# A change to a kernel

A Trainium2 kernel in raw Bass. Each change is traced through the code before it is run; then its result is given, and at the end why.

## The inputs

From the reference program:

~~~python
kernel_name = 'mk_dlrm_tower_d1_rec_r8_1dcc26'
~~~

The reference program's inputs, by name, type and shape:

~~~text
dense_ctx: float32 [512, 16]
ids: int32 [512, 32]
tbl_0: float32 [12500, 256]
tbl_1: float32 [1250, 256]
tbl_2: float32 [12500, 256]
tbl_3: float32 [1000, 256]
tbl_4: float32 [12500, 256]
tbl_5: float32 [1250, 256]
tbl_6: float32 [1250, 256]
tbl_7: float32 [1250, 256]
tbl_8: float32 [1250, 256]
tbl_9: float32 [12500, 256]
tbl_10: float32 [12500, 256]
tbl_11: float32 [1250, 256]
tbl_12: float32 [1000, 256]
tbl_13: float32 [1000, 256]
tbl_14: float32 [1250, 256]
tbl_15: float32 [1250, 256]
tbl_16: float32 [12500, 256]
tbl_17: float32 [12500, 256]
tbl_18: float32 [1250, 256]
tbl_19: float32 [1000, 256]
tbl_20: float32 [12500, 256]
tbl_21: float32 [1250, 256]
tbl_22: float32 [1250, 256]
tbl_23: float32 [1250, 256]
tbl_24: float32 [1000, 256]
tbl_25: float32 [1250, 256]
tbl_26: float32 [1250, 256]
tbl_27: float32 [1250, 256]
tbl_28: float32 [1000, 256]
tbl_29: float32 [1000, 256]
tbl_30: float32 [1000, 256]
tbl_31: float32 [1250, 256]
W_top1: float32 [512, 512]
b_top1: float32 [512]
W_top2: float32 [512, 256]
b_top2: float32 [256]
W_top3: float32 [256, 1]
~~~

## The kernel

This version passes the check below.

~~~python
from contextlib import ExitStack
import concourse.bass as bass
import numpy as np
from concourse import mybir
F32 = mybir.dt.float32
I32 = mybir.dt.int32
ALU = mybir.AluOpType
ACT = mybir.ActivationFunctionType
P = 128
B = 512
F = 32
D = 256
KD = D // P
CTX = 16
H1, H2 = 512, 256
KH1, KH2 = H1 // P, H2 // P
J = P // F
HALF = 64
NH = B // HALF
G = HALF // J
PAIRS = G // 2
UNIT = 4
SLOTS = G
XT_SLOTS = 4
Q = 4
MM = F // Q
def halves(engine, half):
    half(0, 0, True, False)
    with engine.Fori(0, (NH - 2) // 2) as turn:
        half(turn * 2 + 1, 1, False, False)
        half(turn * 2 + 2, 0, False, False)
    half(NH - 1, 1, False, True)
def dlrm_tower(nc, table, ids, base, eye, ctx_t, w1z, w1c, b1, w2, b2, w3, y):
    with ExitStack() as stack:
        def sbuf(name, shape, dt=F32):
            return stack.enter_context(nc.sbuf_tensor(name, shape, dt))
        def psum(name, shape):
            return stack.enter_context(nc.psum_tensor(name, shape, F32))
        def sem(name):
            return stack.enter_context(nc.semaphore(name))
        ids_sb = sbuf("ids_sb", [P, B // J], I32)
        base_sb = sbuf("base_sb", [P, B // J], I32)
        row_number = sbuf("row_number", [P, B // J], I32)
        rows = sbuf("rows", [P, SLOTS, D])
        identity = sbuf("identity", [P, P])
        xt = sbuf("xt", [P, XT_SLOTS, 2, KD, P])
        z = sbuf("z", [P, 2, MM, HALF])
        ctx_sb = sbuf("ctx_sb", [CTX, B])
        w1z_sb = sbuf("w1z_sb", [P, MM, H1])
        w1c_sb = sbuf("w1c_sb", [CTX, H1])
        w2_sb = sbuf("w2_sb", [P, KH1, H2])
        w3_sb = sbuf("w3_sb", [P, KH2])
        b1_sb = sbuf("b1_sb", [P, KH1])
        b2_sb = sbuf("b2_sb", [P, KH2])
        h1_sb = sbuf("h1_sb", [P, KH1, HALF])
        h2_sb = sbuf("h2_sb", [P, KH2, HALF])
        y_sb = sbuf("y_sb", [1, B])
        xt_ps = [psum(f"xt_ps{i}", [P, 2, KD, P]) for i in range(2)]
        gram_ps = [psum(f"gram_ps{i}", [P, 2 * UNIT, P]) for i in range(2)]
        h1_ps = psum("h1_ps", [P, 512])
        h2_ps = psum("h2_ps", [P, 512])
        ids_loaded = sem("ids_loaded")
        ctx_loaded = sem("ctx_loaded")
        w1_loaded = sem("w1_loaded")
        w23_loaded = sem("w23_loaded")
        identity_loaded = sem("identity_loaded")
        numbered = sem("numbered")
        rows_landed = [sem(f"rows_landed{i}") for i in range(SLOTS)]
        rows_transposed = sem("rows_transposed")
        xt_ready = [sem("xt_even_ready"), sem("xt_odd_ready")]
        gram_ready = sem("gram_ready")
        z_dve = sem("z_dve")
        z_act = sem("z_act")
        h1_done = sem("h1_done")
        h1_ready = sem("h1_ready")
        h2_done = sem("h2_done")
        h2_ready = sem("h2_ready")
        y_done = sem("y_done")
        y_ready = sem("y_ready")
        y_stored = sem("y_stored")
        block = stack.enter_context(nc.Block())
        @block.sync
        def _(sp):
            sp.dma_start(ids_sb[:], ids).then_inc(ids_loaded, 16)
            sp.dma_start(base_sb[:], base).then_inc(ids_loaded, 16)
            sp.dma_start(identity[:], eye).then_inc(identity_loaded, 16)
            sp.dma_start(ctx_sb[:], ctx_t).then_inc(ctx_loaded, 16)
            sp.dma_start(w1c_sb[:], w1c).then_inc(ctx_loaded, 16)
            sp.dma_start(w1z_sb[:], w1z).then_inc(w1_loaded, 16)
            sp.dma_start(b1_sb[:], b1).then_inc(w23_loaded, 16)
            sp.dma_start(b2_sb[:], b2).then_inc(w23_loaded, 16)
            sp.dma_start(w2_sb[:], w2.rearrange("(k p) n -> p k n", p=P)).then_inc(w23_loaded, 16)
            sp.dma_start(w3_sb[:], w3).then_inc(w23_loaded, 16)
            sp.wait_ge(y_ready, NH)
            sp.dma_start(y.rearrange("b o -> o b"), y_sb[:]).then_inc(y_stored, 16)
            sp.wait_ge(y_stored, 16)
        @block.gpsimd
        def _(pool):
            pool.wait_ge(numbered, 1)
            for n in range(B // J):
                if n >= SLOTS:
                    pool.wait_ge(rows_transposed, n + 1 - SLOTS)
                nc.gpsimd.indirect_dma_start(
                    rows[:, n % SLOTS, :], None, table,
                    bass.IndirectOffsetOnAxis(ap=row_number[:, n:n + 1], axis=0),
                ).then_inc(rows_landed[n % SLOTS], 16)
        def copy_xt(engine, copy, h, i, first):
            if not first or i >= XT_SLOTS:
                engine.wait_ge(gram_ready, h * PAIRS + (i + 1 - XT_SLOTS))
            engine.wait_ge(rows_transposed, h * G + 2 * (i + 1))
            copy(xt[:, i % XT_SLOTS], xt_ps[i % 2][:]).then_inc(xt_ready[i % 2], 1)
        def regroup(engine, copy, quadrants, done, h, parity, u, first):
            engine.wait_ge(gram_ready, h * PAIRS + UNIT * (u + 1))
            if u == 0 and not first:
                engine.wait_ge(h1_done, h - 1)
            zv = z[:, parity].rearrange("p m (g j) -> p m g j", j=J)
            for j in quadrants:
                block_j = gram_ps[u][F * j:F * j + F, :, F * j:F * j + F].rearrange("p g (m q) -> p m g q", q=Q)
                for q in range(Q):
                    last = copy(zv[F * q:F * q + F, :, 2 * UNIT * u:2 * UNIT * (u + 1), j], block_j[:, :, :, q])
            last.then_inc(done, 1)
        @block.vector
        def _(dve):
            copy = nc.vector.tensor_copy
            def relu2(h):
                dve.wait_ge(h2_done, h + 1)
                dve.wait_ge(y_done, h)
                for k in range(KH2):
                    last = nc.vector.tensor_scalar(h2_sb[:, k, :], h2_ps[:, k * HALF:(k + 1) * HALF],
                                                   b2_sb[:, k:k + 1], 0.0, ALU.add, ALU.max)
                last.then_inc(h2_ready, 1)
            def keep_y(h):
                dve.wait_ge(y_done, h + 1)
                copy(y_sb[0:1, bass.ds(h * HALF, HALF)], h2_ps[0:1, KH2 * HALF:(KH2 + 1) * HALF]).then_inc(y_ready, 1)
            def half(h, parity, first, last):
                copy_xt(dve, copy, h, 0, first)
                if not first:
                    regroup(dve, copy, (0, 1), z_dve, h - 1, 1 - parity, 1, False)
                copy_xt(dve, copy, h, 2, first)
                copy_xt(dve, copy, h, 4, first)
                regroup(dve, copy, (0, 1), z_dve, h, parity, 0, first)
                if not first:
                    relu2(h - 1)
                copy_xt(dve, copy, h, 6, first)
                if not first:
                    keep_y(h - 1)
            dve.wait_ge(ids_loaded, 32)
            nc.vector.tensor_tensor(row_number[:], ids_sb[:], base_sb[:], ALU.add).then_inc(numbered, 1)
            dve.wait_ge(w23_loaded, 64)
            halves(nc.vector, half)
            regroup(dve, copy, (0, 1), z_dve, NH - 1, 1, 1, False)
            relu2(NH - 1)
            keep_y(NH - 1)
        @block.scalar
        def _(act):
            copy = nc.scalar.copy
            def relu1(h):
                act.wait_ge(h1_done, h + 1)
                act.wait_ge(h2_done, h)
                for k in range(KH1):
                    last = nc.scalar.activation(h1_sb[:, k, :], h1_ps[:, k * HALF:(k + 1) * HALF], ACT.Relu,
                                                bias=b1_sb[:, k:k + 1])
                last.then_inc(h1_ready, 1)
            def half(h, parity, first, last):
                if not first:
                    regroup(act, copy, (2, 3), z_act, h - 1, 1 - parity, 1, False)
                copy_xt(act, copy, h, 1, first)
                copy_xt(act, copy, h, 3, first)
                if not first:
                    relu1(h - 1)
                regroup(act, copy, (2, 3), z_act, h, parity, 0, first)
                copy_xt(act, copy, h, 5, first)
                copy_xt(act, copy, h, 7, first)
            act.wait_ge(w23_loaded, 64)
            halves(nc.scalar, half)
            regroup(act, copy, (2, 3), z_act, NH - 1, 1, 1, False)
            relu1(NH - 1)
        @block.tensor
        def _(pe):
            def transposes(h, i):
                pe.wait_ge(xt_ready[i % 2], h * (PAIRS // 2) + i // 2)
                for r in range(2):
                    g = 2 * i + r
                    pe.wait_ge(rows_landed[g], (h + 1) * 16)
                    for k in range(KD):
                        last = nc.tensor.transpose(xt_ps[i % 2][:, r, k, :], rows[:, g, k * P:(k + 1) * P], identity[:])
                    last.then_inc(rows_transposed, 1)
            def gram(h, i, first):
                u = i // UNIT
                pe.wait_ge(xt_ready[i % 2], h * (PAIRS // 2) + i // 2 + 1)
                if i % UNIT == 0 and (u or not first):
                    pe.wait_ge(z_dve, h * 2 + (u - 1))
                    pe.wait_ge(z_act, h * 2 + (u - 1))
                for r in range(2):
                    for k in range(KD):
                        x = xt[:, i % XT_SLOTS, r, k, :]
                        last = nc.tensor.matmul(gram_ps[u][:, 2 * (i % UNIT) + r, :], x, x, start=(k == 0),
                                                stop=(k == KD - 1))
                last.then_inc(gram_ready, 1)
            def layer1(h, parity):
                pe.wait_ge(z_dve, h * 2 + 2)
                pe.wait_ge(z_act, h * 2 + 2)
                pe.wait_ge(h1_ready, h)
                for n in range(KH1):
                    out = h1_ps[:, n * HALF:(n + 1) * HALF]
                    nc.tensor.matmul(out, w1c_sb[:, n * P:(n + 1) * P], ctx_sb[:, bass.ds(h * HALF, HALF)],
                                     start=True, stop=False)
                    for m in range(MM):
                        last = nc.tensor.matmul(out, w1z_sb[:, m, n * P:(n + 1) * P], z[:, parity, m, :], start=False,
                                                stop=(m == MM - 1))
                last.then_inc(h1_done, 1)
            def layer2(h):
                pe.wait_ge(h1_ready, h + 1)
                pe.wait_ge(y_ready, h)
                for n in range(KH2):
                    for k in range(KH1):
                        last = nc.tensor.matmul(h2_ps[:, n * HALF:(n + 1) * HALF], w2_sb[:, k, n * P:(n + 1) * P],
                                                h1_sb[:, k, :], start=(k == 0), stop=(k == KH1 - 1))
                last.then_inc(h2_done, 1)
            def layer3(h):
                pe.wait_ge(h2_ready, h + 1)
                for k in range(KH2):
                    last = nc.tensor.matmul(h2_ps[0:1, KH2 * HALF:(KH2 + 1) * HALF], w3_sb[:, k:k + 1], h2_sb[:, k, :],
                                            start=(k == 0), stop=(k == KH2 - 1))
                last.then_inc(y_done, 1)
            def half(h, parity, first, last):
                for i in range(PAIRS):
                    transposes(h, i)
                    if i:
                        gram(h, i - 1, first)
                    elif not first:
                        gram(h - 1, PAIRS - 1, False)
                    if not first:
                        if i == 2:
                            layer1(h - 1, 1 - parity)
                        if i == 4:
                            layer2(h - 1)
                        if i == 6:
                            layer3(h - 1)
            pe.wait_ge(identity_loaded, 16)
            pe.wait_ge(ctx_loaded, 32)
            pe.wait_ge(w1_loaded, 16)
            pe.wait_ge(w23_loaded, 64)
            halves(nc.tensor, half)
            gram(NH - 1, PAIRS - 1, False)
            layer1(NH - 1, 1)
            layer2(NH - 1)
            layer3(NH - 1)
def kernel(**inputs):
    import concourse.bacc as bacc
    from concourse.bass_utils import run_bass_kernel_spmd
    tables = [np.asarray(inputs[f"tbl_{f}"]) for f in range(F)]
    first_row = np.concatenate([[0], np.cumsum([t.shape[0] for t in tables])[:-1]]).astype(np.int32)
    w1 = np.asarray(inputs["W_top1"])
    n, m = np.triu_indices(F, k=1)
    w1z = np.zeros((P, MM, H1), w1.dtype)
    w1z[F * (m % Q) + n, m // Q] = w1[:len(n)]
    arrays = {
        "table": np.concatenate(tables),
        "ids": np.ascontiguousarray(np.asarray(inputs["ids"]).reshape(B // J, P).T),
        "base": np.repeat(np.tile(first_row, J)[:, None], B // J, axis=1),
        "eye": np.eye(P, dtype=np.float32),
        "ctx_t": np.ascontiguousarray(np.asarray(inputs["dense_ctx"]).T),
        "w1z": w1z,
        "w1c": np.ascontiguousarray(w1[len(n):]),
        "b1": np.ascontiguousarray(np.asarray(inputs["b_top1"]).reshape(KH1, P).T),
        "w2": np.asarray(inputs["W_top2"]),
        "b2": np.ascontiguousarray(np.asarray(inputs["b_top2"]).reshape(KH2, P).T),
        "w3": np.ascontiguousarray(np.asarray(inputs["W_top3"]).reshape(KH2, P).T),
    }
    nc = bacc.Bacc("TRN2", target_bir_lowering=False, num_devices=1)
    drams = [nc.dram_tensor(f"in_{name}", a.shape, mybir.dt.from_np(a.dtype), kind="ExternalInput").ap()
             for name, a in arrays.items()]
    y = nc.dram_tensor("out_y", (B, 1), F32, kind="ExternalOutput").ap()
    dlrm_tower(nc, *drams, y)
    result = run_bass_kernel_spmd(nc, [{f"in_{name}": a for name, a in arrays.items()}], core_ids=[0])
    return result.results[0]["out_y"]
~~~

## The check

Each version is built for the chip and then run in the instruction-level simulator with its race detector on. The run must end, and the outputs must be finite and agree with the reference within bounds. A version can fail by a data race, a semaphore race, a deadlock, NaN or inf, wrong values, a read of memory that it has not written, or a refusal by the build. The simulator fills memory that was never written with NaN and refuses most reads of bytes that still belong to an earlier tile.

## Change 1, to the kernel above

~~~diff
--- before.py
+++ after.py
@@ -15,22 +15,26 @@
 H1, H2 = 512, 256
 KH1, KH2 = H1 // P, H2 // P
 J = P // F
-HALF = 64
-NH = B // HALF
-G = HALF // J
+N = 128
+NQ = B // N
+G = N // J
 PAIRS = G // 2
 UNIT = 4
-SLOTS = G
+UNITS = PAIRS // UNIT
+SLOTS = 16
 XT_SLOTS = 4
+S = F // 2
 Q = 4
-MM = F // Q
-def halves(engine, half):
-    half(0, 0, True, False)
-    with engine.Fori(0, (NH - 2) // 2) as turn:
-        half(turn * 2 + 1, 1, False, False)
-        half(turn * 2 + 2, 0, False, False)
-    half(NH - 1, 1, False, True)
-def dlrm_tower(nc, table, ids, base, eye, ctx_t, w1z, w1c, b1, w2, b2, w3, y):
+MM = S // Q
+LANE = np.arange(F)[:, None]
+SLOT = np.arange(S)[None, :]
+TAKES_UPPER = np.where(LANE < S, LANE >= SLOT, LANE - S < SLOT)
+def quarters(engine, quarter):
+    quarter(0, True)
+    with engine.Fori(0, NQ - 2) as turn:
+        quarter(turn + 1, False)
+    quarter(NQ - 1, False)
+def dlrm_tower(nc, table, ids, base, eye, takes_upper, ctx_t, w1z, w1c, b1, w2, b2, w3, y):
     with ExitStack() as stack:
         def sbuf(name, shape, dt=F32):
             return stack.enter_context(nc.sbuf_tensor(name, shape, dt))
@@ -43,8 +47,9 @@
         row_number = sbuf("row_number", [P, B // J], I32)
         rows = sbuf("rows", [P, SLOTS, D])
         identity = sbuf("identity", [P, P])
+        upper_sb = sbuf("upper_sb", [P, S, 2 * UNIT], I32)
         xt = sbuf("xt", [P, XT_SLOTS, 2, KD, P])
-        z = sbuf("z", [P, 2, MM, HALF])
+        z = sbuf("z", [P, MM, N])
         ctx_sb = sbuf("ctx_sb", [CTX, B])
         w1z_sb = sbuf("w1z_sb", [P, MM, H1])
         w1c_sb = sbuf("w1c_sb", [CTX, H1])
@@ -52,25 +57,33 @@
         w3_sb = sbuf("w3_sb", [P, KH2])
         b1_sb = sbuf("b1_sb", [P, KH1])
         b2_sb = sbuf("b2_sb", [P, KH2])
-        h1_sb = sbuf("h1_sb", [P, KH1, HALF])
-        h2_sb = sbuf("h2_sb", [P, KH2, HALF])
+        h1_sb = sbuf("h1_sb", [P, KH1, N])
+        h2_sb = sbuf("h2_sb", [P, KH2, N])
         y_sb = sbuf("y_sb", [1, B])
         xt_ps = [psum(f"xt_ps{i}", [P, 2, KD, P]) for i in range(2)]
         gram_ps = [psum(f"gram_ps{i}", [P, 2 * UNIT, P]) for i in range(2)]
-        h1_ps = psum("h1_ps", [P, 512])
-        h2_ps = psum("h2_ps", [P, 512])
+        mlp_ps = [psum(f"mlp_ps{i}", [P, 4, N]) for i in range(2)]
+        h1_ps = [mlp_ps[k % 2][:, k // 2, :] for k in range(KH1)]
+        h2_ps = [mlp_ps[k % 2][:, 2, :] for k in range(KH2)]
+        y_ps = mlp_ps[0][0:1, 3, :]
         ids_loaded = sem("ids_loaded")
+        base_loaded = sem("base_loaded")
+        identity_loaded = sem("identity_loaded")
+        upper_loaded = sem("upper_loaded")
         ctx_loaded = sem("ctx_loaded")
         w1_loaded = sem("w1_loaded")
-        w23_loaded = sem("w23_loaded")
-        identity_loaded = sem("identity_loaded")
+        b1_loaded = sem("b1_loaded")
+        w2_loaded = sem("w2_loaded")
+        b2_loaded = sem("b2_loaded")
+        w3_loaded = sem("w3_loaded")
         numbered = sem("numbered")
         rows_landed = [sem(f"rows_landed{i}") for i in range(SLOTS)]
         rows_transposed = sem("rows_transposed")
         xt_ready = [sem("xt_even_ready"), sem("xt_odd_ready")]
         gram_ready = sem("gram_ready")
-        z_dve = sem("z_dve")
-        z_act = sem("z_act")
+        z_lower_ready = sem("z_lower_ready")
+        z_lower_seen = sem("z_lower_seen")
+        z_ready = sem("z_ready")
         h1_done = sem("h1_done")
         h1_ready = sem("h1_ready")
         h2_done = sem("h2_done")
@@ -82,16 +95,16 @@
         @block.sync
         def _(sp):
             sp.dma_start(ids_sb[:], ids).then_inc(ids_loaded, 16)
-            sp.dma_start(base_sb[:], base).then_inc(ids_loaded, 16)
             sp.dma_start(identity[:], eye).then_inc(identity_loaded, 16)
+            sp.dma_start(upper_sb[:], takes_upper).then_inc(upper_loaded, 16)
             sp.dma_start(ctx_sb[:], ctx_t).then_inc(ctx_loaded, 16)
             sp.dma_start(w1c_sb[:], w1c).then_inc(ctx_loaded, 16)
             sp.dma_start(w1z_sb[:], w1z).then_inc(w1_loaded, 16)
-            sp.dma_start(b1_sb[:], b1).then_inc(w23_loaded, 16)
-            sp.dma_start(b2_sb[:], b2).then_inc(w23_loaded, 16)
-            sp.dma_start(w2_sb[:], w2.rearrange("(k p) n -> p k n", p=P)).then_inc(w23_loaded, 16)
-            sp.dma_start(w3_sb[:], w3).then_inc(w23_loaded, 16)
-            sp.wait_ge(y_ready, NH)
+            sp.dma_start(b1_sb[:], b1).then_inc(b1_loaded, 16)
+            sp.dma_start(w2_sb[:], w2.rearrange("(k p) n -> p k n", p=P)).then_inc(w2_loaded, 16)
+            sp.dma_start(b2_sb[:], b2).then_inc(b2_loaded, 16)
+            sp.dma_start(w3_sb[:], w3).then_inc(w3_loaded, 16)
+            sp.wait_ge(y_ready, NQ)
             sp.dma_start(y.rearrange("b o -> o b"), y_sb[:]).then_inc(y_stored, 16)
             sp.wait_ge(y_stored, 16)
         @block.gpsimd
@@ -104,165 +117,177 @@
                     rows[:, n % SLOTS, :], None, table,
                     bass.IndirectOffsetOnAxis(ap=row_number[:, n:n + 1], axis=0),
                 ).then_inc(rows_landed[n % SLOTS], 16)
-        def copy_xt(engine, copy, h, i, first):
+        def copy_xt(engine, copy, t, i, first):
             if not first or i >= XT_SLOTS:
-                engine.wait_ge(gram_ready, h * PAIRS + (i + 1 - XT_SLOTS))
-            engine.wait_ge(rows_transposed, h * G + 2 * (i + 1))
+                engine.wait_ge(gram_ready, t * PAIRS + (i + 1 - XT_SLOTS))
+            engine.wait_ge(rows_transposed, t * G + 2 * (i + 1))
             copy(xt[:, i % XT_SLOTS], xt_ps[i % 2][:]).then_inc(xt_ready[i % 2], 1)
-        def regroup(engine, copy, quadrants, done, h, parity, u, first):
-            engine.wait_ge(gram_ready, h * PAIRS + UNIT * (u + 1))
-            if u == 0 and not first:
-                engine.wait_ge(h1_done, h - 1)
-            zv = z[:, parity].rearrange("p m (g j) -> p m g j", j=J)
-            for j in quadrants:
-                block_j = gram_ps[u][F * j:F * j + F, :, F * j:F * j + F].rearrange("p g (m q) -> p m g q", q=Q)
-                for q in range(Q):
-                    last = copy(zv[F * q:F * q + F, :, 2 * UNIT * u:2 * UNIT * (u + 1), j], block_j[:, :, :, q])
-            last.then_inc(done, 1)
+        def regroup_steps(u, j):
+            to = z[:].rearrange("p m (g j) -> p m g j", j=J)
+            dots = gram_ps[u % 2][F * j:F * j + F, :, F * j:F * j + F].rearrange("p g (c m q) -> p c m g q", c=2, q=Q)
+            upper = upper_sb[F * j:F * j + F].rearrange("p (m q) g -> p m q g", q=Q)
+            for q in range(Q):
+                yield (to[F * q:F * q + F, :, 2 * UNIT * u:2 * UNIT * (u + 1), j], dots[:, 0, :, :, q],
+                       dots[:, 1, :, :, q], upper[:, :, q, :])
         @block.vector
         def _(dve):
-            copy = nc.vector.tensor_copy
-            def relu2(h):
-                dve.wait_ge(h2_done, h + 1)
-                dve.wait_ge(y_done, h)
+            def regroup_upper(t, u):
+                dve.wait_ge(upper_loaded, 16)
+                for j in range(J):
+                    dve.wait_ge(z_lower_ready, t * (UNITS * J) + (u * J + j + 1)).then_inc(z_lower_seen, 1)
+                    for z_to, _, upper_dots, upper in regroup_steps(u, j):
+                        last = nc.vector.copy_predicated(z_to, upper, upper_dots)
+                last.then_inc(z_ready, 1)
+            def relu2(t):
+                dve.wait_ge(b2_loaded, 16)
                 for k in range(KH2):
-                    last = nc.vector.tensor_scalar(h2_sb[:, k, :], h2_ps[:, k * HALF:(k + 1) * HALF],
-                                                   b2_sb[:, k:k + 1], 0.0, ALU.add, ALU.max)
-                last.then_inc(h2_ready, 1)
-            def keep_y(h):
-                dve.wait_ge(y_done, h + 1)
-                copy(y_sb[0:1, bass.ds(h * HALF, HALF)], h2_ps[0:1, KH2 * HALF:(KH2 + 1) * HALF]).then_inc(y_ready, 1)
-            def half(h, parity, first, last):
-                copy_xt(dve, copy, h, 0, first)
-                if not first:
-                    regroup(dve, copy, (0, 1), z_dve, h - 1, 1 - parity, 1, False)
-                copy_xt(dve, copy, h, 2, first)
-                copy_xt(dve, copy, h, 4, first)
-                regroup(dve, copy, (0, 1), z_dve, h, parity, 0, first)
-                if not first:
-                    relu2(h - 1)
-                copy_xt(dve, copy, h, 6, first)
-                if not first:
-                    keep_y(h - 1)
-            dve.wait_ge(ids_loaded, 32)
+                    dve.wait_ge(h2_done, t * KH2 + (k + 1))
+                    nc.vector.tensor_scalar(h2_sb[:, k, :], h2_ps[k], b2_sb[:, k:k + 1], 0.0, ALU.add,
+                                            ALU.max).then_inc(h2_ready, 1)
+            def keep_y(t):
+                dve.wait_ge(y_done, t + 1)
+                nc.vector.tensor_copy(y_sb[0:1, bass.ds(t * N, N)], y_ps).then_inc(y_ready, 1)
+            def quarter(t, first):
+                for i in range(0, PAIRS, 2):
+                    copy_xt(dve, nc.vector.tensor_copy, t, i, first)
+                    if i == 0 and not first:
+                        regroup_upper(t - 1, UNITS - 1)
+                    if i and i % UNIT == 0:
+                        regroup_upper(t, i // UNIT - 1)
+                    if i == 4 and not first:
+                        relu2(t - 1)
+                    if i == 6 and not first:
+                        keep_y(t - 1)
+            dve.wait_ge(ids_loaded, 16)
+            dve.wait_ge(base_loaded, 16)
             nc.vector.tensor_tensor(row_number[:], ids_sb[:], base_sb[:], ALU.add).then_inc(numbered, 1)
-            dve.wait_ge(w23_loaded, 64)
-            halves(nc.vector, half)
-            regroup(dve, copy, (0, 1), z_dve, NH - 1, 1, 1, False)
-            relu2(NH - 1)
-            keep_y(NH - 1)
+            quarters(nc.vector, quarter)
+            regroup_upper(NQ - 1, UNITS - 1)
+            relu2(NQ - 1)
+            keep_y(NQ - 1)
         @block.scalar
         def _(act):
-            copy = nc.scalar.copy
-            def relu1(h):
-                act.wait_ge(h1_done, h + 1)
-                act.wait_ge(h2_done, h)
+            def regroup_lower(t, u):
+                act.wait_ge(gram_ready, t * PAIRS + UNIT * (u + 1))
+                for j in range(J):
+                    for z_to, lower_dots, _, _ in regroup_steps(u, j):
+                        last = nc.scalar.copy(z_to, lower_dots)
+                    last.then_inc(z_lower_ready, 1)
+            def relu1(t):
+                act.wait_ge(b1_loaded, 16)
                 for k in range(KH1):
-                    last = nc.scalar.activation(h1_sb[:, k, :], h1_ps[:, k * HALF:(k + 1) * HALF], ACT.Relu,
-                                                bias=b1_sb[:, k:k + 1])
-                last.then_inc(h1_ready, 1)
-            def half(h, parity, first, last):
+                    act.wait_ge(h1_done, t * KH1 + (k + 1))
+                    nc.scalar.activation(h1_sb[:, k, :], h1_ps[k], ACT.Relu,
+                                         bias=b1_sb[:, k:k + 1]).then_inc(h1_ready, 1)
+            def quarter(t, first):
                 if not first:
-                    regroup(act, copy, (2, 3), z_act, h - 1, 1 - parity, 1, False)
-                copy_xt(act, copy, h, 1, first)
-                copy_xt(act, copy, h, 3, first)
-                if not first:
-                    relu1(h - 1)
-                regroup(act, copy, (2, 3), z_act, h, parity, 0, first)
-                copy_xt(act, copy, h, 5, first)
-                copy_xt(act, copy, h, 7, first)
-            act.wait_ge(w23_loaded, 64)
-            halves(nc.scalar, half)
-            regroup(act, copy, (2, 3), z_act, NH - 1, 1, 1, False)
-            relu1(NH - 1)
+                    regroup_lower(t - 1, UNITS - 1)
+                for i in range(1, PAIRS, 2):
+                    copy_xt(act, nc.scalar.copy, t, i, first)
+                    if i == 1 and not first:
+                        relu1(t - 1)
+                    if i % UNIT == 3 and i < PAIRS - 1:
+                        regroup_lower(t, i // UNIT)
+            act.dma_start(base_sb[:], base).then_inc(base_loaded, 16)
+            quarters(nc.scalar, quarter)
+            regroup_lower(NQ - 1, UNITS - 1)
+            relu1(NQ - 1)
         @block.tensor
         def _(pe):
-            def transposes(h, i):
-                pe.wait_ge(xt_ready[i % 2], h * (PAIRS // 2) + i // 2)
+            def transposes(t, i, first):
+                if not first or i >= 2:
+                    pe.wait_ge(xt_ready[i % 2], t * (PAIRS // 2) + i // 2)
                 for r in range(2):
                     g = 2 * i + r
-                    pe.wait_ge(rows_landed[g], (h + 1) * 16)
+                    pe.wait_ge(rows_landed[g % SLOTS], t * (G // SLOTS * 16) + (g // SLOTS + 1) * 16)
                     for k in range(KD):
-                        last = nc.tensor.transpose(xt_ps[i % 2][:, r, k, :], rows[:, g, k * P:(k + 1) * P], identity[:])
+                        last = nc.tensor.transpose(xt_ps[i % 2][:, r, k, :], rows[:, g % SLOTS, k * P:(k + 1) * P],
+                                                   identity[:])
                     last.then_inc(rows_transposed, 1)
-            def gram(h, i, first):
+            def gram(t, i, first):
                 u = i // UNIT
-                pe.wait_ge(xt_ready[i % 2], h * (PAIRS // 2) + i // 2 + 1)
-                if i % UNIT == 0 and (u or not first):
-                    pe.wait_ge(z_dve, h * 2 + (u - 1))
-                    pe.wait_ge(z_act, h * 2 + (u - 1))
+                pe.wait_ge(xt_ready[i % 2], t * (PAIRS // 2) + (i // 2 + 1))
+                if i % UNIT == 0 and (u >= 2 or not first):
+                    pe.wait_ge(z_ready, t * UNITS + (u - 1))
                 for r in range(2):
                     for k in range(KD):
                         x = xt[:, i % XT_SLOTS, r, k, :]
-                        last = nc.tensor.matmul(gram_ps[u][:, 2 * (i % UNIT) + r, :], x, x, start=(k == 0),
+                        last = nc.tensor.matmul(gram_ps[u % 2][:, 2 * (i % UNIT) + r, :], x, x, start=(k == 0),
                                                 stop=(k == KD - 1))
                 last.then_inc(gram_ready, 1)
-            def layer1(h, parity):
-                pe.wait_ge(z_dve, h * 2 + 2)
-                pe.wait_ge(z_act, h * 2 + 2)
-                pe.wait_ge(h1_ready, h)
+            def layer1(t):
+                pe.wait_ge(ctx_loaded, 32)
+                pe.wait_ge(w1_loaded, 16)
+                pe.wait_ge(z_ready, (t + 1) * UNITS)
                 for n in range(KH1):
-                    out = h1_ps[:, n * HALF:(n + 1) * HALF]
-                    nc.tensor.matmul(out, w1c_sb[:, n * P:(n + 1) * P], ctx_sb[:, bass.ds(h * HALF, HALF)],
+                    if n >= 2:
+                        pe.wait_ge(h1_ready, t * KH1 + (n - 1))
+                    nc.tensor.matmul(h1_ps[n], w1c_sb[:, n * P:(n + 1) * P], ctx_sb[:, bass.ds(t * N, N)],
                                      start=True, stop=False)
                     for m in range(MM):
-                        last = nc.tensor.matmul(out, w1z_sb[:, m, n * P:(n + 1) * P], z[:, parity, m, :], start=False,
-                                                stop=(m == MM - 1))
-                last.then_inc(h1_done, 1)
-            def layer2(h):
-                pe.wait_ge(h1_ready, h + 1)
-                pe.wait_ge(y_ready, h)
+                        last = nc.tensor.matmul(h1_ps[n], w1z_sb[:, m, n * P:(n + 1) * P], z[:, m, :],
+                                                start=False, stop=(m == MM - 1))
+                    last.then_inc(h1_done, 1)
+            def layer2(t):
+                pe.wait_ge(w2_loaded, 16)
+                pe.wait_ge(h1_ready, t * KH1 + (KH1 - 1))
                 for n in range(KH2):
                     for k in range(KH1):
-                        last = nc.tensor.matmul(h2_ps[:, n * HALF:(n + 1) * HALF], w2_sb[:, k, n * P:(n + 1) * P],
-                                                h1_sb[:, k, :], start=(k == 0), stop=(k == KH1 - 1))
-                last.then_inc(h2_done, 1)
-            def layer3(h):
-                pe.wait_ge(h2_ready, h + 1)
+                        if n == 0 and k == KH1 - 1:
+                            pe.wait_ge(h1_ready, t * KH1 + KH1)
+                        last = nc.tensor.matmul(h2_ps[n], w2_sb[:, k, n * P:(n + 1) * P], h1_sb[:, k, :],
+                                                start=(k == 0), stop=(k == KH1 - 1))
+                    last.then_inc(h2_done, 1)
+            def layer3(t):
+                pe.wait_ge(w3_loaded, 16)
                 for k in range(KH2):
-                    last = nc.tensor.matmul(h2_ps[0:1, KH2 * HALF:(KH2 + 1) * HALF], w3_sb[:, k:k + 1], h2_sb[:, k, :],
-                                            start=(k == 0), stop=(k == KH2 - 1))
+                    pe.wait_ge(h2_ready, t * KH2 + (k + 1))
+                    last = nc.tensor.matmul(y_ps, w3_sb[:, k:k + 1], h2_sb[:, k, :], start=(k == 0),
+                                            stop=(k == KH2 - 1))
                 last.then_inc(y_done, 1)
-            def half(h, parity, first, last):
+            def quarter(t, first):
                 for i in range(PAIRS):
-                    transposes(h, i)
+                    transposes(t, i, first)
                     if i:
-                        gram(h, i - 1, first)
+                        gram(t, i - 1, first)
                     elif not first:
-                        gram(h - 1, PAIRS - 1, False)
+                        gram(t - 1, PAIRS - 1, False)
                     if not first:
                         if i == 2:
-                            layer1(h - 1, 1 - parity)
-                        if i == 4:
-                            layer2(h - 1)
-                        if i == 6:
-                            layer3(h - 1)
+                            layer1(t - 1)
+                        if i == 3:
+                            layer2(t - 1)
+                        if i == 5:
+                            layer3(t - 1)
             pe.wait_ge(identity_loaded, 16)
-            pe.wait_ge(ctx_loaded, 32)
-            pe.wait_ge(w1_loaded, 16)
-            pe.wait_ge(w23_loaded, 64)
-            halves(nc.tensor, half)
-            gram(NH - 1, PAIRS - 1, False)
-            layer1(NH - 1, 1)
-            layer2(NH - 1)
-            layer3(NH - 1)
+            quarters(nc.tensor, quarter)
+            gram(NQ - 1, PAIRS - 1, False)
+            layer1(NQ - 1)
+            layer2(NQ - 1)
+            layer3(NQ - 1)
 def kernel(**inputs):
     import concourse.bacc as bacc
     from concourse.bass_utils import run_bass_kernel_spmd
     tables = [np.asarray(inputs[f"tbl_{f}"]) for f in range(F)]
     first_row = np.concatenate([[0], np.cumsum([t.shape[0] for t in tables])[:-1]]).astype(np.int32)
     w1 = np.asarray(inputs["W_top1"])
-    n, m = np.triu_indices(F, k=1)
+    pair_row = np.zeros((F, F), np.int64)
+    pair_row[np.triu_indices(F, k=1)] = np.arange(F * (F - 1) // 2)
     w1z = np.zeros((P, MM, H1), w1.dtype)
-    w1z[F * (m % Q) + n, m // Q] = w1[:len(n)]
+    for lane in range(F):
+        for slot in range(S):
+            other = slot + S * int(TAKES_UPPER[lane, slot])
+            if lane != other and not (lane >= S and other == lane - S):
+                w1z[F * (slot % Q) + lane, slot // Q] = w1[pair_row[min(lane, other), max(lane, other)]]
     arrays = {
         "table": np.concatenate(tables),
         "ids": np.ascontiguousarray(np.asarray(inputs["ids"]).reshape(B // J, P).T),
         "base": np.repeat(np.tile(first_row, J)[:, None], B // J, axis=1),
         "eye": np.eye(P, dtype=np.float32),
+        "takes_upper": np.repeat(np.tile(TAKES_UPPER.astype(np.int32), (J, 1))[:, :, None], 2 * UNIT, axis=2),
         "ctx_t": np.ascontiguousarray(np.asarray(inputs["dense_ctx"]).T),
         "w1z": w1z,
-        "w1c": np.ascontiguousarray(w1[len(n):]),
+        "w1c": np.ascontiguousarray(w1[F * (F - 1) // 2:]),
         "b1": np.ascontiguousarray(np.asarray(inputs["b_top1"]).reshape(KH1, P).T),
         "w2": np.asarray(inputs["W_top2"]),
         "b2": np.ascontiguousarray(np.asarray(inputs["b_top2"]).reshape(KH2, P).T),
~~~

### Trace

1. The diff, in order.
 - Constants: `N=128`, `NQ=4`, `G=32`, `PAIRS=16`, `UNITS=4`, `SLOTS=16`, `S=16`, `MM=4`, and a table `TAKES_UPPER`.
 - `quarters`: t=0, a loop for t=1,2, then t=3.
 - Buffers: new `upper_sb`; `z` is single; `h1_sb` and `h2_sb` are wider; `mlp_ps` is two banks holding h1, h2 and y.
 - Semaphores: loads are split; `z_lower_ready`, `z_lower_seen` and `z_ready` are new.
 - SP: `base` moves to ACT; `upper_sb` is loaded.
 - `copy_xt`'s `h` is renamed `t`; `regroup_steps` gives lower and upper dots.
 - DVE: `regroup_upper` with `copy_predicated`; per-k `relu2`.
 - ACT: `regroup_lower`; per-k `relu1`.
 - PE: modulo slots, two gram buffers over four units, per-n waits in the layers.
 - Host: `w1z` packing and the mask.

2. Space. In PSUM, `xt_ps` is 2·2·128·4 = 2048 bytes, one bank each. `gram_ps` is 8·128·4 = 4096, two banks each, and `mlp_ps` is 4·128·4 = 2048, one bank each. That is 2+4+2 = 8 banks, exactly full. SBUF's largest tiles are `rows` at 16 KiB, `xt` and `w1z_sb` at 8 KiB each, which is far from 208 KiB.

3. Gather slots. Gather n waits `rows_transposed >= n+1-16`, so the slot was read. For t=1, g=20 (slot 4) PE waits `1*32 + 2*16 = 64`. Slot 4 receives n=4, 20, 36, 52, and n=52 is the fourth, count 64. The last, t=3, g=31, waits 96+32 = 128, the eighth gather of slot 15. Each slot has one gather in flight, so its increments cannot mix.

4. `xt` and `xt_ps`. Copy i waits `gram_ready >= t*16+i-3`, i.e. gram i-4 finished with that slot; t=1, i=0 gives 13, gram 12 of t=0. `transposes` waits `t*8 + i//2`, which is copy i-2. The omitted wait at t=0, i<2 was a wait for zero. These close.

5. Gram buffers. Unit u overwrites unit u-2's bank pair. At i%4==0 PE waits `z_ready >= t*4+u-1`; t=0, u=2 gives 1, unit 0; t=1, u=0 gives 3, unit 2 of t=0. `z_ready` rises on the last predicated copy, which follows all four `z_lower_ready` steps of that unit, so ACT's reads are covered as well.

6. Do ACT and DVE collide in a gram bank? DVE begins quadrant j only after `z_lower_ready >= t*16+u*4+j+1`; ACT has left j by then and reads j+1 or later. The Trainium skill's PSUM page states that different quadrants of one bank may be accessed together. ACT's next visit to those banks needs unit u+2 grams, which step 5 orders after DVE.

7. Does ACT overwrite the single `z` while layer1 still reads it? `regroup_lower(t, 0)` follows copy 3 on ACT; `relu1(t-1)` came at i==1 and waited `h1_done` to (t-1)*4+4, on the final layer1 matmul. So all z reads of t-1 have ended. DVE's writes for t follow ACT's. Concurrent writes by ACT (j+1) and DVE (j) touch different column strides.

8. `mlp_ps` bank 0 holds h1[0], h1[2], h2[0], y; bank 1 holds h1[1], h1[3], h2[1].
 - layer1 n=2 waits `h1_ready >= t*4+1`, so relu of h1[0] is over; n=3 waits +2.
 - layer2 n=0 (bank 0) waits +3, h1[2] read; before k=3 it waits +4, covering bank 1 for n=1.
 - layer3 writes bank 0 after `h2_ready >= t*2+1`, while DVE may read h2[1] in bank 1.
 - Next layer1 n=0 writes bank 0: is `keep_y(t-1)` over? No `y_ready` wait remains on PE. It waits `z_ready >= (t+1)*4`, raised by `regroup_upper(t,3)`, which follows `keep_y(t-1)` (quarter t, i==6) on DVE. ScalarE, VectorE queues are strict FIFO by the skill's PSUM page, and the increment fires at completion of the later DVE instruction, so the order holds.
 
 Accumulation groups in a bank run one after another, so no `start` clears an open group.

9. Removed waits. `relu1` lost `h2_done`: it now waits `h1_done` of layer1(t), and layer2(t-1) comes earlier on PE, whose matmuls complete in program order, so `h1_sb` reads are done. `relu2` lost `y_done`: `h2_done(t)` follows layer3(t-1) likewise. Weight waits moved to first use: `ctx`, `w1` in layer1, `w2` in layer2, `w3` in layer3, `b1`, `b2` in the relus, `upper_loaded` in `regroup_upper`, `base_loaded` before the add. Each buffer has its own count, except that `ctx_sb` and `w1c_sb` share `ctx_loaded`, which waits the full 32.

10. Deadlock, quarter t=1.
 - PE i=0: transposes 0, gram(0,15). ACT then does `regroup_lower(0,3)`; DVE, after copy 0, does its upper half, giving `z_ready` 4.
 - PE i=2: transposes 2, gram 1, layer1(0), which needs `relu1` steps; ACT reaches them after copy 1, whose transposes are done.
 - PE i=3: transposes 3, gram 2, layer2(0). PE i=4: transposes 4, gram 3, freeing ACT's unit 0 after copy 3.
 - DVE: copy 4, upper unit 0, `relu2(0)`; PE i=5 layer3 needs only that. DVE copy 6 needs transposes 6, after layer3; then `keep_y`.
 - Gram 8 needs unit 0 (`z_ready` 5), gram 12 unit 1 (6), raised after DVE copies 4 and 8.
 
 No cycle. The tail runs gram(3,15), both regroups, layers, in matching order.

11. Operands. `dots[:,1,:,:,q]`, the mask slice and `z_to` are all [32,4,8]. One PSUM tensor input and one SBUF mask are read, so there is no pair of SBUF inputs in different quadrants. The output at 32q against inputs at 32j is the same shift that the earlier copies used. `wait_ge(...).then_inc(z_lower_seen, 1)` adds to a semaphore nobody waits on. The Trainium skill does not say what `copy_predicated` demands of mask dtype; int32 matches the 4-byte data.

12. Values. Both below 16: only the smaller lane with slot>lane takes the lower. Both at 16 or above: lane-16<slot takes the upper, once. Cross (a, b+16): lane a takes it if a>=b, lane b+16 if b>=a; the tie is dropped by `other == lane - S`. Every pair occurs once. Slot = 4m+q lands at partition 32q+lane, plane m, as in `w1z`. Columns g*4+j match the batch order. Argument order matches the `arrays` order, with `takes_upper` after `eye`.

13. Weighing. No fault was found. The riskiest access is layer1's write of bank 0 against `keep_y`, closed by `pe.wait_ge(z_ready, (t + 1) * UNITS)`. Remaining doubt lies in the builder's acceptance of `copy_predicated` and the increment on a wait. A pass is expected.

Verdict before the run: it passes the check (chance of passing: 82 in 100).

### Result

The version passed the check.

## Why change 1 passed

A near version failed with a data race:

~~~text
PsumBankConflict: PSUM bank conflict (core 0): Activation READ(h1_ps) and the earlier PE WRITE(h1_ps) both use PSUM bank 6, partitions 0-31, and nothing orders them: the earlier instruction is PE instruction #159 and engine Activation is only synchronized with PE instructions through #153.
Prior Instruction I-1621 :  PE Matmult out=[dt.float32@h1_ps_set+256:[[512, 128], [1, 128]]] in=[dt.float32@ctx_sb_set:R[PE_tmp_1609][[512, 16], [1, 128]], dt.float32@w1c_sb_set+256:[[512, 16], [1, 128]]] start_tensor_calc=True stop_tensor_calc=False tile_size=(32, 128) tile_position=(0, 0) 
[cut]
~~~

From that version to this one (the hunks that bear on the fault; 2 others are left out):

~~~diff
--- before.py
+++ after.py
@@ -63,6 +63,8 @@
         xt_ps = [psum(f"xt_ps{i}", [P, 2, KD, P]) for i in range(2)]
         gram_ps = [psum(f"gram_ps{i}", [P, 2 * UNIT, P]) for i in range(2)]
-        h1_ps = psum("h1_ps", [P, KH1, N])
-        h2_ps = psum("h2_ps", [P, KH1, N])
+        mlp_ps = [psum(f"mlp_ps{i}", [P, 4, N]) for i in range(2)]
+        h1_ps = [mlp_ps[k % 2][:, k // 2, :] for k in range(KH1)]
+        h2_ps = [mlp_ps[k % 2][:, 2, :] for k in range(KH2)]
+        y_ps = mlp_ps[0][0:1, 3, :]
         ids_loaded = sem("ids_loaded")
         base_loaded = sem("base_loaded")
@@ -140,9 +143,9 @@
                 for k in range(KH2):
                     dve.wait_ge(h2_done, t * KH2 + (k + 1))
-                    nc.vector.tensor_scalar(h2_sb[:, k, :], h2_ps[:, k, :], b2_sb[:, k:k + 1], 0.0, ALU.add,
+                    nc.vector.tensor_scalar(h2_sb[:, k, :], h2_ps[k], b2_sb[:, k:k + 1], 0.0, ALU.add,
                                             ALU.max).then_inc(h2_ready, 1)
             def keep_y(t):
                 dve.wait_ge(y_done, t + 1)
-                nc.vector.tensor_copy(y_sb[0:1, bass.ds(t * N, N)], h2_ps[0:1, KH2, :]).then_inc(y_ready, 1)
+                nc.vector.tensor_copy(y_sb[0:1, bass.ds(t * N, N)], y_ps).then_inc(y_ready, 1)
             def quarter(t, first):
                 for i in range(0, PAIRS, 2):
@@ -175,5 +178,5 @@
                 for k in range(KH1):
                     act.wait_ge(h1_done, t * KH1 + (k + 1))
-                    nc.scalar.activation(h1_sb[:, k, :], h1_ps[:, k, :], ACT.Relu,
+                    nc.scalar.activation(h1_sb[:, k, :], h1_ps[k], ACT.Relu,
                                          bias=b1_sb[:, k:k + 1]).then_inc(h1_ready, 1)
             def quarter(t, first):
@@ -218,17 +221,20 @@
                 pe.wait_ge(z_ready, (t + 1) * UNITS)
                 for n in range(KH1):
-                    nc.tensor.matmul(h1_ps[:, n, :], w1c_sb[:, n * P:(n + 1) * P], ctx_sb[:, bass.ds(t * N, N)],
+                    if n >= 2:
+                        pe.wait_ge(h1_ready, t * KH1 + (n - 1))
+                    nc.tensor.matmul(h1_ps[n], w1c_sb[:, n * P:(n + 1) * P], ctx_sb[:, bass.ds(t * N, N)],
                                      start=True, stop=False)
                     for m in range(MM):
-                        last = nc.tensor.matmul(h1_ps[:, n, :], w1z_sb[:, m, n * P:(n + 1) * P], z[:, m, :],
+                        last = nc.tensor.matmul(h1_ps[n], w1z_sb[:, m, n * P:(n + 1) * P], z[:, m, :],
                                                 start=False, stop=(m == MM - 1))
                     last.then_inc(h1_done, 1)
             def layer2(t):
                 pe.wait_ge(w2_loaded, 16)
+                pe.wait_ge(h1_ready, t * KH1 + (KH1 - 1))
                 for n in range(KH2):
                     for k in range(KH1):
-                        if n == 0:
-                            pe.wait_ge(h1_ready, t * KH1 + (k + 1))
-                        last = nc.tensor.matmul(h2_ps[:, n, :], w2_sb[:, k, n * P:(n + 1) * P], h1_sb[:, k, :],
+                        if n == 0 and k == KH1 - 1:
+                            pe.wait_ge(h1_ready, t * KH1 + KH1)
+                        last = nc.tensor.matmul(h2_ps[n], w2_sb[:, k, n * P:(n + 1) * P], h1_sb[:, k, :],
                                                 start=(k == 0), stop=(k == KH1 - 1))
                     last.then_inc(h2_done, 1)
@@ -237,5 +243,5 @@
                 for k in range(KH2):
                     pe.wait_ge(h2_ready, t * KH2 + (k + 1))
-                    last = nc.tensor.matmul(h2_ps[0:1, KH2, :], w3_sb[:, k:k + 1], h2_sb[:, k, :], start=(k == 0),
+                    last = nc.tensor.matmul(y_ps, w3_sb[:, k:k + 1], h2_sb[:, k, :], start=(k == 0),
                                             stop=(k == KH2 - 1))
                 last.then_inc(y_done, 1)
~~~

The riskiest place is the per-block handover between `layer1` on PE and `relu1` on ACT. `h1_done` now rises per block, so ACT reads one block while PE writes the next.

The rule comes from the PSUM skill page, and the message agrees: two engines may not use one bank and quadrant at once, even at disjoint columns. In the near version `h1_ps = psum("h1_ps", [P, KH1, N])` took 4·128·4 = 2048 bytes, one bank, and `layer1` waited for no relu between blocks. The named write is block n=2: offset +256 in both `h1_ps_set` and `w1c_sb_set`. Each block is five matmuls, so ACT, synchronized through #153, had likely waited for n=0 only, with n=2 starting at #159.

Here `mlp_ps[k % 2][:, k // 2, :]` puts neighbouring blocks in different banks. `pe.wait_ge(h1_ready, t * KH1 + (n - 1))` makes n=2 wait for relu 0 and n=3 for relu 1. Before `layer2` writes bank 0, PE waits `t * KH1 + (KH1 - 1)`, so relu 2 has ended; the full count comes before bank 1 is written. `h2_ps` alternates likewise; `y_ps` stays in bank 0, and `layer3` writes it only after its first `h2_ready` wait, when DVE has read `h2_ps[0]`. The kernel before the change waited for a whole layer's `h1_done` and `h1_ready`.

On a chip. No chip run of this version is shown, and a pass in the simulator leaves that open.

The trace in hindsight. The forecast was right. Step 8 decided it: it lists which blocks share each `mlp_ps` bank and matches the rewrites it names to their `h1_ready`, `h2_ready` or `z_ready` waits, which is what the near version's message tests. Its `keep_y` argument also holds: `regroup_upper(t, 3)` runs on DVE after `keep_y(t-1)`. Step 11 left `copy_predicated`'s mask dtype open and step 13 the increment on a wait; the result settles that the build and simulator accept both. Why `z_lower_seen` was added is not shown.

To carry over. When a layer's handover is split into per-block semaphores, check which PSUM bank each block occupies and that the producer waits for the last reader of that bank and quadrant, not merely of the same columns.
